# Rescaled inverse iteration, with its linear term computed on GpSimd and the loop handshakes between PE, Vector, Scalar and GpSimd rearranged

A Trainium2 kernel in raw Bass, reviewed for correctness before it was run.

## The reference

~~~python
import numpy as np
import jax
import jax.numpy as jnp
def _softmax(x, axis=-1):
    return jax.nn.softmax(x, axis=axis)
def _gelu(x):
    return jax.nn.gelu(x, approximate=True)
def _silu(x):
    return jax.nn.silu(x)
def _sigmoid(x):
    return jax.nn.sigmoid(x)
def _layernorm(x, axis=-1, eps=1e-05):
    m = jnp.mean(x, axis=axis, keepdims=True)
    v = jnp.var(x, axis=axis, keepdims=True)
    return (x - m) / jnp.sqrt(v + eps)
def _scatter_add(tgt, idx, src, axis=0):
    return tgt.at[idx].add(src)
def _segment_sum(src, seg, n):
    return jax.ops.segment_sum(src, seg, n)
kernel_name = 'mk_decoder_postln_d1_seqx_r8_4365b9'
def setup_inputs(seed: int=0):
    np.random.seed(seed)
    _w = jnp.asarray
    def _rec_inputs():
        import jax
        import jax.numpy as jnp
        _rk = jax.random.key(seed)
        x = -0.0003929 + 0.9999 * jax.random.normal(jax.random.fold_in(_rk, 1), (8, 128, 128), jnp.float32)
        _lenS = 128 - jax.random.randint(jax.random.fold_in(_rk, 7), (8,), 0, max(1, 128 // 4) + 1, jnp.int32)
        _lenS2 = 77 - jax.random.randint(jax.random.fold_in(_rk, 8), (8,), 0, max(1, 77 // 4) + 1, jnp.int32)
        _ctx_1024P = jax.random.normal(jax.random.fold_in(_rk, 11), (8, 16, 128), jnp.float32)
        _ctx_1024c = jax.random.dirichlet(jax.random.fold_in(_rk, 511), 0.3 * jnp.ones((16,), jnp.float32), (8, 77))
        _ctx_1024t = jnp.einsum('bsk,bkd->bsd', _ctx_1024c, _ctx_1024P)
        _ctx_1024t = _ctx_1024t * jax.lax.rsqrt(jnp.mean(jnp.square(_ctx_1024t)) + 1e-12) * 0.953939
        ctx_1024 = -3.05549e-07 + 0.0199987 * (_ctx_1024t + 0.3 * jax.random.normal(jax.random.fold_in(_rk, 611), (8, 77, 128), jnp.float32))
        return (x, ctx_1024)
    x, ctx_1024 = _rec_inputs()
    def _L0_attn_setup():
        import jax, jax.numpy as jnp
        import numpy as np
        H = 16
        DH = 64
        M = 32
        ITERS = 6
        K = 13
        def moore_penrose_inverse(a, iters=ITERS):
            a_abs = jnp.abs(a)
            col = a_abs.sum(axis=-1)
            row = a_abs.sum(axis=-2)
            z = jnp.swapaxes(a, -1, -2) / (jnp.max(col) * jnp.max(row))
            I = jnp.eye(a.shape[-1], dtype=a.dtype)
            for _ in range(iters):
                az = a @ z
                z = 0.25 * z @ (13 * I - az @ (15 * I - az @ (7 * I - az)))
            return z
        key = jax.random.key(seed)
        k1, k2, k3, k4 = jax.random.split(key, 4)
        b, n, dim = (4, 512, 128)
        inner = H * DH
        x = jax.random.normal(k1, (b, n, dim), dtype=jnp.float32)
        w_qkv = jax.random.normal(k2, (dim, 3 * inner), dtype=jnp.float32) * 0.02
        w_conv = jax.random.normal(k3, (H, 1, K, 1), dtype=jnp.float32) * 0.1
        w_fc = jax.random.normal(k4, (inner, dim), dtype=jnp.float32) * 0.02
        b_fc = jnp.zeros((dim,), dtype=jnp.float32)
        return {'x': x, 'w_qkv': w_qkv, 'w_conv': w_conv, 'w_fc': w_fc, 'b_fc': b_fc}
    _L0_attn_all = _L0_attn_setup()
    _L0_attn_in = {k: v for k, v in _L0_attn_all.items() if k in ('w_qkv', 'w_conv', 'w_fc', 'b_fc')}
    del _L0_attn_all
    def _L0_xattn_setup():
        import jax, jax.numpy as jnp
        import numpy as np
        E, T, H, F = (8, 256, 128, 512)
        key = jax.random.key(seed)
        k1, k2, k3 = jax.random.split(key, 3)
        x = jax.random.normal(k1, (E, T, H), dtype=jnp.float32)
        w1 = jax.random.normal(k2, (E, F, H), dtype=jnp.float32) * 0.02
        w2 = jax.random.normal(k3, (E, F, H), dtype=jnp.float32) * 0.02
        return {'x': x, 'w1': w1, 'w2': w2}
    _L0_xattn_all = _L0_xattn_setup()
    _L0_xattn_in = {k: v for k, v in _L0_xattn_all.items() if k in ()}
    del _L0_xattn_all
    def _L0_ffn_setup():
        import jax, jax.numpy as jnp
        import numpy as np
        NUM_EXPERTS = 8
        N_EMBD = 128
        D_FF = 4 * N_EMBD
        B, S = (4, 256)
        key = jax.random.key(seed)
        ks = jax.random.split(key, 6)
        x = jax.random.normal(ks[0], (B, S, N_EMBD), dtype=jnp.float32)
        gate_w = jax.random.normal(ks[1], (N_EMBD, NUM_EXPERTS), dtype=jnp.float32) * 0.02
        w1 = jax.random.normal(ks[2], (NUM_EXPERTS, N_EMBD, D_FF), dtype=jnp.float32) * 0.02
        b1 = jnp.zeros((NUM_EXPERTS, D_FF), dtype=jnp.float32)
        w2 = jax.random.normal(ks[3], (NUM_EXPERTS, D_FF, N_EMBD), dtype=jnp.float32) * 0.02
        b2 = jnp.zeros((NUM_EXPERTS, N_EMBD), dtype=jnp.float32)
        return {'x': x, 'gate_w': gate_w, 'w1': w1, 'b1': b1, 'w2': w2, 'b2': b2}
    _L0_ffn_all = _L0_ffn_setup()
    _L0_ffn_in = {k: v for k, v in _L0_ffn_all.items() if k in ('gate_w', 'w1', 'b1', 'w2', 'b2')}
    del _L0_ffn_all
    return {'x': x, 'ctx_1024': ctx_1024, 'L0_attn_w_qkv': _L0_attn_in['w_qkv'], 'L0_attn_w_conv': _L0_attn_in['w_conv'], 'L0_attn_w_fc': _L0_attn_in['w_fc'], 'L0_attn_b_fc': _L0_attn_in['b_fc'], 'L0_ffn_gate_w': _L0_ffn_in['gate_w'], 'L0_ffn_w1': _L0_ffn_in['w1'], 'L0_ffn_b1': _L0_ffn_in['b1'], 'L0_ffn_w2': _L0_ffn_in['w2'], 'L0_ffn_b2': _L0_ffn_in['b2']}
def reference(x, ctx_1024, L0_attn_w_qkv, L0_attn_w_conv, L0_attn_w_fc, L0_attn_b_fc, L0_ffn_gate_w, L0_ffn_w1, L0_ffn_b1, L0_ffn_w2, L0_ffn_b2):
    import jax
    import jax.numpy as jnp
    def _L0_attn_ref(x, w_qkv, w_conv, w_fc, b_fc):
        import jax, jax.numpy as jnp
        import numpy as np
        H = 16
        DH = 64
        M = 32
        ITERS = 6
        K = 13
        def moore_penrose_inverse(a, iters=ITERS):
            a_abs = jnp.abs(a)
            col = a_abs.sum(axis=-1)
            row = a_abs.sum(axis=-2)
            z = jnp.swapaxes(a, -1, -2) / (jnp.max(col) * jnp.max(row))
            I = jnp.eye(a.shape[-1], dtype=a.dtype)
            for _ in range(iters):
                az = a @ z
                z = 0.25 * z @ (13 * I - az @ (15 * I - az @ (7 * I - az)))
            return z
        b, n, dim = x.shape
        scale = DH ** (-0.5)
        qkv = x @ w_qkv
        q, k, v = jnp.split(qkv, 3, axis=-1)
        split_heads = lambda t: t.reshape(b, n, H, DH).transpose(0, 2, 1, 3)
        q, k, v = (split_heads(q) * scale, split_heads(k), split_heads(v))
        l = n // M
        q_l = q.reshape(b, H, M, l, DH).sum(axis=3) / l
        k_l = k.reshape(b, H, M, l, DH).sum(axis=3) / l
        sim1 = jnp.einsum('bhid,bhjd->bhij', q, k_l)
        sim2 = jnp.einsum('bhid,bhjd->bhij', q_l, k_l)
        sim3 = jnp.einsum('bhid,bhjd->bhij', q_l, k)
        attn1 = jax.nn.softmax(sim1, axis=-1)
        attn2 = jax.nn.softmax(sim2, axis=-1)
        attn3 = jax.nn.softmax(sim3, axis=-1)
        attn2_inv = moore_penrose_inverse(attn2)
        out = attn1 @ attn2_inv @ (attn3 @ v)
        res = jax.lax.conv_general_dilated(out, w_conv, window_strides=(1, 1), padding=((K // 2, K // 2), (0, 0)), feature_group_count=H, dimension_numbers=('NCHW', 'OIHW', 'NCHW'))
        out = out + res
        out = out.transpose(0, 2, 1, 3).reshape(b, n, H * DH)
        out = out @ w_fc + b_fc
        return out
    def _L0_xattn_ref(x, w1, w2):
        import jax, jax.numpy as jnp
        import numpy as np
        E, T, H, F = (8, 256, 128, 512)
        h = jnp.einsum('eth,efh->etf', x, w1)
        a = jax.nn.gelu(h, approximate=True)
        return jnp.einsum('etf,efh->eth', a, w2)
    def _L0_ffn_ref(x, gate_w, w1, b1, w2, b2):
        import jax, jax.numpy as jnp
        import numpy as np
        NUM_EXPERTS = 8
        N_EMBD = 128
        D_FF = 4 * N_EMBD
        B, S = (4, 256)
        Bb, Ss, D = x.shape
        x_flat = x.reshape(-1, D)
        router_logits = x_flat @ gate_w
        router_probs = jax.nn.softmax(router_logits, axis=-1)
        expert_idx = jnp.argmax(router_probs, axis=-1)
        expert_w = jnp.take_along_axis(router_probs, expert_idx[:, None], axis=1)[:, 0]
        out = jnp.zeros_like(x_flat)
        for e in range(NUM_EXPERTS):
            h = jax.nn.gelu(x_flat @ w1[e] + b1[e], approximate=False)
            y = h @ w2[e] + b2[e]
            sel = expert_idx == e
            out = out + jnp.where(sel, expert_w, 0.0)[:, None] * y
        return out.reshape(Bb, Ss, D)
    x = _layernorm(x + _L0_attn_ref(x, L0_attn_w_qkv, L0_attn_w_conv, L0_attn_w_fc, L0_attn_b_fc), axis=-1)
    x = _layernorm(x + _L0_xattn_ref(x, ctx_1024, ctx_1024), axis=-1)
    x = _layernorm(x + _L0_ffn_ref(x, L0_ffn_gate_w, L0_ffn_w1, L0_ffn_b1, L0_ffn_w2, L0_ffn_b2), axis=-1)
    return x
_drawn_inputs = setup_inputs
def setup_inputs(seed=0):
    import zlib
    import numpy as np
    out = dict(_drawn_inputs(seed))
    spreads = {'L0_attn_b_fc': (0.0, 0.1), 'L0_ffn_b1': (0.0, 0.8), 'L0_ffn_b2': (0.0, 0.474)}
    factors = {'L0_attn_w_qkv': 3.92,
     'L0_attn_w_conv': 8.0,
     'L0_attn_w_fc': 3.918,
     'L0_ffn_gate_w': 3.067,
     'L0_ffn_w1': 6.172,
     'L0_ffn_w2': 5.602}
    for name, (base, spread) in spreads.items():
        noise = np.random.default_rng([zlib.crc32(name.encode()), seed]).standard_normal(out[name].shape)
        drawn = base * np.exp(spread * noise) if base else spread * noise
        out[name] = jnp.asarray(drawn.astype(out[name].dtype))
    for name, factor in factors.items():
        out[name] = (out[name] * factor).astype(out[name].dtype)
    return out
~~~

## The kernel before

This version passed the check below.

Parts that the change does not touch are left out, as marked.

~~~python
from contextlib import ExitStack
import concourse.bass as bass
from concourse import mybir
F32 = mybir.dt.float32
U32 = mybir.dt.uint32
ALU = mybir.AluOpType
ACT = mybir.ActivationFunctionType
AX_X = mybir.AxisListType.X
P = 128
B, N, D = 8, 128, 128
H, DH = 16, 64
M = 32
L = N // M
ITERS = 6
K = 13
S = 77
E, F = 8, 512
FK = F // P
PAIRS = H // 2
HG = H // 4
GROUPS = B * HG
CH = 4
GC = GROUPS // CH
RING = 3
PV_BANKS = (1, 2, 5)
QM_BANKS = (6, 7, 0)
CT_BANKS = (7, 0, 3, 4)
NB = B * N // P + E - 1
EPS = 1e-5
BANK = 512
QKL_BANKS = (6, 7, 0, 1, 4, 5, 6, 7)
WT_BANKS = (4, 5, 0, 1, 6, 7)
GG_VECTOR = (5, 7, 9, 11, 13, 15)
U_VECTOR = (0, 2)
U_SCALAR = (1, 3, 4, 5, 6, 7)
GG_SCALAR = tuple(h for h in range(H) if h not in GG_VECTOR)
ROW = D + 2
NS = 4
LOADS = ((NS, 6), (0, NS), (6, NB))
POWERS = NB - 2
SKEW = 4
NO_ROW = 2048.0
W1_SLOTS, B2_SLOTS = 8, 8
HB = B // 2
DE = D + E + 1
ROUND = 1.5 * 2.0 ** 30
EARLY = 4
XA_BANK = (6, 4)
def cubic_factors():
    r = 4.0
    for _ in range(60):
        r -= (((r - 7) * r + 15) * r - 13) / ((3 * r - 14) * r + 15)
    return r, r - 7, 13 / r
ROOT, QB, QA = cubic_factors()
def program(nc, x, ctx_in, w_qkv, w_conv, w_fc, b_fc, gate_w, w1, b1, w2, b2, out):
    ctx = ExitStack()
    with ctx:
        def sb(name, shape, dtype=F32):
            return ctx.enter_context(nc.sbuf_tensor(name, shape, dtype))
        def sem(name):
            return ctx.enter_context(nc.semaphore(name))
        banks = ctx.enter_context(nc.psum_tensor("banks", [P, 8, BANK], F32))
        bank = [banks[:, i, :] for i in range(8)]
        ident = sb("ident", [P, P])
        eye_a = sb("eye_a", [P, M])
        ones = sb("ones", [1, P])
        x_sb = sb("x_sb", [P, B, D])
        xT = sb("xT", [P, B * N])
        wqkv = sb("wqkv", [P, 3 * H * DH])
        WT = sb("WT", [P, 3, PAIRS, D])
        wfc = sb("wfc", [P, PAIRS, D])
        NV = sb("NV", [P, H, D])
        qkl = sb("qkl", [P, PAIRS, 2, B * M])
        GG = sb("GG", [P, B, 2, H, M])
# ... lines 75 to 77 left out
        YT = sb("YT", [P, 2, BANK])
        A2 = sb("A2", [P, GROUPS, M])
        A2T = sb("A2T", [P, GROUPS, M])
        V = sb("V", [P, GROUPS, 2, M])
        MM = sb("MM", [P, GROUPS, 2, M])
        GB = sb("GB", [P, GROUPS, M])
# ... lines 84 to 107 left out
        U = gg_flat[:, 4096:8192].rearrange("p (b g d) -> p b g d", b=B, g=HG)
        CT = A1[:].rearrange("p b h m -> p (b h m)").rearrange("p (b g n) -> p b g n", b=B, g=HG)
        W = A2T
        xTr = GB[:].rearrange("p g m -> p (g m)").rearrange("p (b n) -> p b n", b=B)
        R = E3
# ... lines 113 to 134 left out
        Q = WT[:].rearrange("p w a d -> p (w a d)")[:, 0:GROUPS * M].rearrange("p (g m) -> p g m", g=GROUPS)
        in_x, in_wq, in_wk, in_wv = sem("in_x"), sem("in_wq"), sem("in_wk"), sem("in_wv")
        in_wfc, in_ctx, in_taps, in_bfc = sem("in_wfc"), sem("in_ctx"), sem("in_taps"), sem("in_bfc")
        in_ffn, in_b1, taps_out, in_T = sem("in_ffn"), sem("in_b1"), sem("taps_out"), sem("in_T")
        zero_done, ident_ready, const_ready = sem("zero_done"), sem("ident_ready"), sem("const_ready")
        taps_zero, taps_rev, taps_ready, xb_ready = (sem("taps_zero"), sem("taps_rev"), sem("taps_ready"),
                                                     sem("xb_ready"))
# ... lines 142 to 148 left out
        GG_mm, GG_scalar, GG_vector = sem("GG_mm"), sem("GG_scalar"), sem("GG_vector")
        peak_ready, peak_mm, cinv_ready, c_mm, c_ready = (sem("peak_ready"), sem("peak_mm"), sem("cinv_ready"),
                                                          sem("c_mm"), sem("c_ready"))
        P0_mm, W0_ready = sem("P0_mm"), sem("W0_ready")
        ctxT_mm, ctxT_ready, b1T_ready = sem("ctxT_mm"), sem("ctxT_ready"), sem("b1T_ready")
        NV_mm, NV_ready = sem("NV_mm"), sem("NV_ready")
        sim1_mm, sim1_shift, exp1_done, rsum1, A1_ready = (sem("sim1_mm"), sem("sim1_shift"), sem("exp1_done"),
                                                           sem("rsum1"), sem("A1_ready"))
        sim3_mm, max3_ready, exp3_done, rsum3, attn3_ready = (sem("sim3_mm"), sem("max3_ready"), sem("exp3_done"),
                                                              sem("rsum3"), sem("attn3_ready"))
        E3T_mm, E3T_ready, YT_mm, YT_ready = sem("E3T_mm"), sem("E3T_ready"), sem("YT_mm"), sem("YT_ready")
        R_mm, R_ready = sem("R_mm"), sem("R_ready")
        CT_mm, CT_ready = sem("CT_mm"), sem("CT_ready")
        PV_mm, MM_ready, Q_ready, QM_mm, V_ready = (sem("PV_mm"), sem("MM_ready"), sem("Q_ready"), sem("QM_mm"),
                                                    sem("V_ready"))
        U_mm, U_vector, U_scalar = sem("U_mm"), sem("U_vector"), sem("U_scalar")
        attn_mm, var_ready, std_ready, x1_ready = sem("attn_mm"), sem("var_ready"), sem("std_ready"), sem("x1_ready")
        x1T_mm, x1T_ready, cs_mm, gx_ready, xa_mm = (sem("x1T_mm"), sem("x1T_ready"), sem("cs_mm"), sem("gx_ready"),
                                                     sem("xa_mm"))
        x2_ready, res_ready, gsum_ready, gwc_ready = sem("x2_ready"), sem("res_ready"), sem("gsum_ready"), sem("gwc_ready")
        ctxg_mm, ctxe_ready, nmr_ready = sem("ctxg_mm"), sem("ctxe_ready"), sem("nmr_ready")
        gate_scaled, gate_exp, weight_ready = sem("gate_scaled"), sem("gate_exp"), sem("weight_ready")
        counting_ready, slot_no_ready, chosen_ready, sorted_mm = (sem("counting_ready"), sem("slot_no_ready"),
# ... lines 172 to 183 left out
                                                               sem("slot_std"), sem("rows_sent"))
        w1_in = [sem(f"w1_in{n}") for n in range(W1_SLOTS)]
        b2_in = [sem(f"b2_in{n}") for n in range(B2_SLOTS)]
        padded = nc.dram_tensor("padded_taps", (H, 2 * P - 1), F32)
        xs_dram = nc.dram_tensor("sorted_tokens", (NB * P, ROW), F32)
        toeplitz = bass.AP(padded, 0, [[1, P], [2 * P - 1, H], [1, N]])
        cols = {}
        at = 0
        for name, n in (("mx2", GROUPS), ("rs2", GROUPS), ("cs", GROUPS), ("rows", GROUPS), ("peak", 2), ("pk", 2),
                        ("prod", 1), ("cinv", 1), ("c", 1), ("mx1", B * H), ("rs1", B * H), ("nm3", B * HG),
                        ("s3", B * HG), ("r3", B * HG), ("bn", 6 * NB), ("mv", 2 * NB), ("sd", NB), ("rstd", NB),
                        ("mhalf", 1), ("pos", 1),
                        ("gmx", B), ("nm", HB), ("grs", B), ("gp", B * E), ("gs", B * E), ("nmr", B), ("gsm", B),
                        ("gm0", (1 + 2 * HB) * E), ("gm1", (1 + 2 * HB) * E), ("tri", E * E),
                        ("nb0", E), ("nb", E), ("start", E), ("base", E), ("cum", 2 * E), ("room", E), ("move", E),
                        ("carry", (1 + HB) * E), ("over", HB * E),
                        ("slots", HB * E), ("slot", B), ("bexp", NB)):
            cols[name] = (at, n)
            at += n
        assert at <= 1440
        def stat(name, lo=0, n=None):
            a, k = cols[name]
            return st[:, a + lo:a + lo + (k if n is None else n)]
        steps = ITERS * CH
        def ring(k):
            return slice(GC * (k % RING), GC * (k % RING) + GC)
        def expert_numbers(engine, lo, hi):
            _, values = nc.values_load_multi_w_load_instructions(expert_u[0:1, lo:hi], engines=[engine], min_val=0,
# ... lines 212 to 221 left out
        def GG_stored(h):
            if h in GG_VECTOR:
                return GG_vector, GG_VECTOR.index(h) + 1
            return GG_scalar, GG_SCALAR.index(h) + 1
        def quad(q):
            return slice(M * q, M * (q + 1))
        block = ctx.enter_context(nc.Block())
        @block.sync
        def _(sp):
# ... lines 231 to 236 left out
            sp.dma_start(ctxn[:], ctx_in.rearrange("b s d -> s b d")).then_inc(in_ctx, 16)
            sp.dma_start(bfc, b_fc.rearrange("(a d) -> a d", a=1).broadcast_to([P, D])).then_inc(in_bfc, 16)
            sp.dma_start(b1n, b1.rearrange("e (k p) -> (e k) p", k=FK)).then_inc(in_b1, 16)
            sp.wait_ge(taps_ready, 1)
# ... lines 241 to 279 left out
        def _(pool):
# ... lines 281 to 285 left out
            nc.gpsimd.memset(ident[:], 0.0).then_inc(zero_done, 1)
            pool.wait_ge(zero_done, 1)
            nc.gpsimd.affine_select(out=ident[:], in_=ident[:], compare_op=ALU.not_equal, fill=1.0, base=0,
                                    pattern=[[-1, P]], channel_multiplier=1).then_inc(ident_ready, 1)
            nc.gpsimd.memset(tapr[:], 0.0).then_inc(taps_zero, 1)
            nc.gpsimd.memset(ones[:], 1.0).then_inc(const_ready, 1)
            for e in range(E):
                nc.gpsimd.memset(prio[:, e:e + 1], float(E - e)).then_inc(const_ready, 1)
            nc.gpsimd.memset(before[:], 1.0).then_inc(route_const, 1)
            nc.gpsimd.memset(ones_pp[:], 1.0).then_inc(route_const, 1)
            nc.gpsimd.memset(below[:], 0.0).then_inc(route_const, 1)
            for j in range(NB):
                nc.gpsimd.memset(block_no[:, j:j + 1], float(P * j)).then_inc(route_const, 1)
            pool.wait_ge(route_const, 3 + NB)
            nc.gpsimd.affine_select(out=before[:], in_=before[:], compare_op=ALU.is_gt, fill=0.0, base=0,
                                    pattern=[[1, P]], channel_multiplier=-1).then_inc(route_const, 1)
            for e in range(1, E):
                nc.gpsimd.memset(below[:, e, 0:e], 1.0).then_inc(route_const, 1)
            pool.wait_ge(taps_zero, 1)
            pool.wait_ge(in_taps, 16)
            first = P - 1 - K // 2
            nc.gpsimd.tensor_copy(tapr[:, first:first + K], taps[:, ::-1]).then_inc(taps_rev, 1)
            pool.wait_ge(taps_rev, 1)
            nc.gpsimd.tensor_scalar(tapr[:, P - 1:P], tapr[:, P - 1:P], 1.0, None, ALU.add).then_inc(taps_ready, 1)
            pool.wait_ge(ident_ready, 1)
            for q in range(4):
                eye = ident[quad(q), quad(q)]
                nc.gpsimd.tensor_scalar(eye_a[quad(q), :], eye, QA, None, ALU.mult).then_inc(const_ready, 1)
            pool.wait_ge(const_ready, 1 + E + 4)
            nc.gpsimd.tensor_copy(res[:, 0:D], ident[:]).then_inc(res_ready, 1)
            nc.gpsimd.memset(res[:, DE - 1:DE], 1.0 / D).then_inc(res_ready, 1)
            pool.wait_ge(xT_ready, 2)
            nc.gpsimd.tensor_copy(xTr, xT[:].rearrange("p (b n) -> p b n", b=B)[:, :, ::-1]).then_inc(xTr_ready, 1)
            pool.wait_ge(in_bfc, 16)
            nc.gpsimd.tensor_tensor(xb[:], x_sb[:], bfc.unsqueeze(1).broadcast_to([P, B, D]), ALU.add
                                    ).then_inc(xb_ready, 1)
            pool.wait_ge(c_ready, 1)
            for n in range(2):
                nc.gpsimd.tensor_scalar(V[:, 16 * n:16 * n + 16, 1, :], A2[:, 16 * n:16 * n + 16], stat("c"), None,
                                        ALU.mult).then_inc(W0_ready, 1)
            for b in range(B):
                pool.wait_ge(rsum3, b + 1)
                nc.gpsimd.tensor_tensor(E3[:, b], E3[:, b], stat("r3", HG * b, HG).unsqueeze(2)
                                        .broadcast_to([P, HG, N]), ALU.mult).then_inc(attn3_ready, 1)
                pool.wait_ge(rsum1, b + 1)
                nc.gpsimd.tensor_tensor(A1[:, b], A1[:, b], stat("rs1", H * b, H).unsqueeze(2)
                                        .broadcast_to([P, H, M]), ALU.mult).then_inc(A1_ready, 1)
            pool.wait_ge(QM_mm, steps)
            nc.gpsimd.memset(xs, 0.0).then_inc(xs_zero, 1)
            pool.wait_ge(counting_ready, 1)
            for n in range(NS):
                nc.gpsimd.tensor_scalar(slot_no[:, P * n:P * n + P], counting[:], float(P * n), None, ALU.add
                                        ).then_inc(slot_no_ready, 1)
            pool.wait_ge(pos_ready, 1)
            for b in range(B):
                nc.gpsimd.tensor_scalar(x2e[:, b, D + 1:ROW], stat("pos"), float(N * b) - NO_ROW, None, ALU.add
                                        ).then_inc(number_ready, 1)
            pool.wait_ge(minus_half, 1)
            def deviation(n):
                lo = HB * (n % 2)
                pool.wait_ge(var_ready, n + 1)
                nc.gpsimd.tensor_tensor(stat("rstd", lo, HB), stat("sd", lo, HB), stat("mhalf").broadcast_to([P, HB]),
                                        ALU.pow).then_inc(std_ready, 1)
            def sort_rows(n, lo, hi):
                pool.wait_ge(x2_ready, hi)
                pool.wait_ge(weight_ready, n + 1)
                pool.wait_ge(slot_ready, n + 1)
                for b in range(lo, hi):
                    nc.gpsimd.indirect_dma_start(out=xs_dram.ap(),
                                                 out_offset=bass.IndirectOffsetOnAxis(slot_u[:, b:b + 1], 0),
                                                 in_=x2e[:, b, :], in_offset=None).then_inc(xs_sent, 16)
            for n in range(3):
                deviation(n)
            pool.wait_ge(xs_cleared, 16)
            pool.wait_ge(number_ready, B)
            sort_rows(0, 0, 2)
            deviation(3)
            sort_rows(0, 2, HB)
            sort_rows(1, HB, B)
            def slot_deviation(j):
                pool.wait_ge(slot_var, j + 1)
                nc.gpsimd.tensor_tensor(stat("rstd", j, 1), stat("sd", j, 1), stat("mhalf"), ALU.pow
                                        ).then_inc(slot_rstd, 1)
            slot_deviation(0)
            for j in range(NB):
                if j + 1 < POWERS:
                    slot_deviation(j + 1)
                pool.wait_ge(number_ready, B + (2 if j < 6 else 3))
                pool.wait_ge(ys_ready, j + 1)
                nc.gpsimd.indirect_dma_start(out=out.rearrange("b n d -> (b n) d"),
                                             out_offset=bass.IndirectOffsetOnAxis(number_u[:, j:j + 1], 0),
# ... lines 377 to 379 left out
        def _(pe):
# ... lines 381 to 398 left out
            def landmarks(p):
# ... lines 400 to 403 left out
                if p >= 6:
                    pe.wait_ge(qkl_even if p % 2 == 0 else qkl_odd, 1)
                for w in range(2):
                    i = mm(bank[QKL_BANKS[p]][:, 256 * w:256 * w + 256], wqkv[:, 1024 * w + P * p:1024 * w + P * p + P],
# ... lines 408 to 444 left out
            def peaks():
# ... lines 446 to 448 left out
                i.then_inc(peak_mm, 1)
            def scale():
                pe.wait_ge(const_ready, 1)
                pe.wait_ge(cinv_ready, 1)
                mm(bank[3][:, 256:257], ones[:], stat("cinv")[0:1, :], start=True, stop=True).then_inc(c_mm, 1)
            def head_values(n, first, second):
                for p in range(4 * n, 4 * n + 4):
# ... lines 456 to 473 left out
            def squares(n):
                for g in range(16 * n, 16 * n + 16):
                    for q in range(4):
                        t = A2T[quad(q), g, :]
                        i = mm(bank[3 + n][quad(q), M * (g % 16):M * (g % 16) + M], t, t, start=True, stop=True)
                i.then_inc(P0_mm, 1)
            def first_of(k, n, q):
                g = GC * (k % RING) + n
                return mm(bank[PV_BANKS[k % RING]][quad(q), 64 * n:64 * n + 64], V[quad(q), g, 0, :], V[quad(q), g],
                          start=True, stop=True)
            def second_of(k, n, q):
                g = GC * (k % RING) + n
                return mm(bank[QM_BANKS[k % RING]][quad((q + 2) % 4), 64 * n:64 * n + 64], Q[quad(q), g, :],
                          MM[quad(q), g], start=True, stop=True)
            def first_product(k):
                for n in range(GC):
                    for q in range(4):
                        i = first_of(k, n, q)
                i.then_inc(PV_mm, 1)
            def both_products(k):
                for n in range(GC):
                    for q in range(4):
                        i = first_of(k + 2, n, q)
                    for q in range(4):
                        j = second_of(k, n, q)
                i.then_inc(PV_mm, 1)
                j.then_inc(QM_mm, 1)
            def convolution(b):
                for h in range(H):
                    i = mm(bank[CT_BANKS[b % 4]][quad(h % 4), N * (h // 4):N * (h // 4) + N], A1[:, b, h, :], Tt[:, h, :],
                           start=True, stop=True)
                i.then_inc(CT_mm, 1)
            pe.wait_ge(in_wfc, 16)
# ... lines 507 to 515 left out
            for s in range(B + 5):
# ... lines 517 to 527 left out
                               xT[:, N * s:N * s + N], start=True, stop=True)
                    i.then_inc(sim3_mm, 1)
                if s == 0:
                    scale()
                    pe.wait_ge(NV_ready, 1)
                    pe.wait_ge(in_b1, 16)
                    small_transposes()
                if s == 1:
                    pe.wait_ge(A2T_ready, 1)
                    pe.wait_ge(c_ready, 1)
                    squares(0)
                if s == 2:
                    pe.wait_ge(ctxT_ready, 1)
                    head_values(1, 0, 4)
                if s == 3:
                    pe.wait_ge(NV_ready, 2)
                    squares(1)
                    pe.wait_ge(b1T_ready, 1)
                if 3 <= s < B + 3:
# ... lines 547 to 559 left out
                if s >= 5:
                    b = s - 5
                    pe.wait_ge(YT_ready, b + 1)
                    if b < 2:
                        pe.wait_ge(V_ready, 2 * (b + 1))
                    if b >= 2:
                        pe.wait_ge(R_ready, b - 1)
                    for h in range(H):
                        i = mm(bank[3 + b % 2][quad(h % 4), P * (h // 4):P * (h // 4) + P],
                               YT[:, b % 2, M * h:M * h + M], NV[:, h, :], start=True, stop=True)
                    i.then_inc(R_mm, 1)
                if s == B + 1:
                    pe.wait_ge(sim1_shift, B)
                    pe.wait_ge(V_ready, 2)
                    pe.wait_ge(W0_ready, 1)
                    first_product(0)
# ... lines 576 to 579 left out
            pe.wait_ge(in_T, 16)
            for b in range(B):
                pe.wait_ge(A1_ready, b + 1)
                if b in (2, 3):
                    pe.wait_ge(R_ready, B + b - 3)
                if b >= 4:
                    pe.wait_ge(CT_ready, b - 3)
                convolution(b)
            pe.wait_ge(CT_ready, 6)
            with pe.Fori(1, steps // RING + 1) as r:
                for i in range(RING):
                    pe.wait_ge(V_ready, RING * r + i)
                    pe.wait_ge(Q_ready, 1).then_inc(Q_ready, -1)
                    both_products(i)
            def U_stored(b):
                if b in U_VECTOR:
                    return U_vector, U_VECTOR.index(b) + 1
                return U_scalar, U_SCALAR.index(b) + 1
            def values(b):
                if b == 3:
                    pe.wait_ge(CT_ready, B)
                if b >= 4:
                    pe.wait_ge(*U_stored(b - 4))
                for g in range(HG):
                    for q in range(4):
                        i = mm(bank[b % 4][quad(q), D * g:D * g + D], W[quad(q), HG * b + g, :],
                               R[quad(q), b, g, :], start=True, stop=True)
                i.then_inc(U_mm, 1)
            def attention_output(b):
# ... lines 609 to 614 left out
            halves = (range(0, B // 2), range(B // 2, B))
            pe.wait_ge(V_ready, steps + CH)
            pe.wait_ge(R_ready, B)
            for b in halves[0]:
# ... lines 619 to 737 left out
        def _(act):
# ... lines 739 to 750 left out
            for n in range(2, 6):
                weights_transposed(n)
                if n in (4, 5):
                    i = n - 4
                    act.wait_ge(sim2_shift, i + 1)
                    nc.scalar.activation(A2[:, 16 * i:16 * i + 16], A2[:, 16 * i:16 * i + 16], ACT.Exp,
                                         scale=DH ** -0.5 / L / L).then_inc(sim2_exp, 1)
            for h in GG_SCALAR:
                act.wait_ge(GG_mm, h + 1)
# ... lines 760 to 769 left out
                nc.scalar.copy(ctxT[:, 4 * n:4 * n + 4, :],
                               bank[7 * n][:, 0:4 * S].rearrange("p (a s) -> p a s", a=4)).then_inc(ctxT_ready, 1)
            def small_transposes():
                contexts(1)
                nc.scalar.copy(counting[:], bank[7][:, BANK - P:BANK]).then_inc(counting_ready, 1)
                nc.scalar.mul(gwc, bank[7][:, BANK - P - E:BANK - P], -1.0 / D).then_inc(gsum_ready, 1)
                nc.scalar.copy(b1T[:], bank[7][:, 4 * S:4 * S + E * FK]).then_inc(b1T_ready, 1)
            def first_P(n):
                act.wait_ge(P0_mm, n + 1)
                act.wait_ge(c_ready, 1)
                nc.scalar.activation(V[:, 16 * n:16 * n + 16, 0, :],
                                     bank[3 + n][:].rearrange("p (g m) -> p g m", g=16),
                                     ACT.Copy, scale=stat("c")).then_inc(V_ready, 2)
            head_values(0, 4, 7)
            contexts(0)
            for s in range(B + 5):
                if 4 <= s < B + 4:
                    act.wait_ge(YT_mm, s - 3)
                    nc.scalar.copy(YT[:, (s - 4) % 2, :], bank[0][:]).then_inc(YT_ready, 1)
                if s < B:
                    act.wait_ge(sim1_shift, s + 1)
                    nc.scalar.activation(A1[:, s], A1[:, s], ACT.Exp, scale=DH ** -0.5 / L).then_inc(exp1_done, 1)
                    act.wait_ge(max3_ready, s + 1)
                    for g in range(HG):
                        nc.scalar.activation(E3[:, s, g, :], bank[5 + s % 2][:, N * g:N * g + N], ACT.Exp,
                                             bias=stat("nm3", HG * s + g, 1), scale=DH ** -0.5 / L,
                                             accum_out=stat("s3", HG * s + g, 1)).then_inc(exp3_done, 1)
                if s == 0:
# ... lines 798 to 806 left out
                    nc.scalar.copy(R[:, b], bank[3 + b % 2][:].rearrange("p (g d) -> p g d", g=HG)).then_inc(R_ready, 1)
            for b in range(B):
                act.wait_ge(CT_mm, b + 1)
                nc.scalar.copy(CT[:, b], bank[CT_BANKS[b % 4]][:].rearrange("p (g n) -> p g n", g=HG)).then_inc(CT_ready, 1)
            for k in range(steps):
                act.wait_ge(QM_mm, k + 1)
                ps = bank[QM_BANKS[k % RING]][:].rearrange("p (g w m) -> p g w m", g=GC, w=2)
                if k >= steps - CH:
                    c = k % CH
                    nc.scalar.mul(W[:, GC * c:GC * c + GC, :], ps[:, :, 1, :], 0.25).then_inc(V_ready, 1)
                else:
                    act.wait_ge(MM_ready, k + 2)
                    nc.scalar.mul(V[:, ring(k + CH)], ps, 0.25).then_inc(V_ready, 1)
            def values(b):
                act.wait_ge(U_mm, b + 1)
                nc.scalar.copy(U[:, b], bank[b % 4][:].rearrange("p (g d) -> p g d", g=HG)).then_inc(U_scalar, 1)
            def transposed(n, done, ready):
                act.wait_ge(done, n + 1)
                nc.scalar.copy(xTn[:, BANK * n:BANK * n + BANK], bank[n][:]).then_inc(ready, 1)
            def context_gelu(n):
                act.wait_ge(cs_mm, n + 1)
                nc.scalar.activation(gx[:, 4 * n:4 * n + 4, :], bank[2 + n][0:S, :].rearrange("p (b n) -> p b n", b=4),
# ... lines 829 to 834 left out
            def second_norm(n):
                for b in range(HB * n, HB * n + HB):
                    nc.scalar.activation(x2[:, b, :], xa_of(b)[:, 0:D], ACT.Identity, bias=stat("nmr", b, 1),
                                         scale=stat("rstd", b, 1)).then_inc(x2_ready, 1)
            def gate_weights(n):
                act.wait_ge(gate_scaled, n + 1)
# ... lines 841 to 850 left out
            def squares():
                act.wait_ge(gates_read, 2)
                nc.scalar.mul(stat("nm").rearrange("p (k b) -> p k b", k=2), xa(1)[:, :, :, DE - 1], -1.0).then_inc(ac, 1)
                act.wait_ge(ac, 3)
                for b in range(HB, B):
# ... lines 856 to 893 left out
        def _(dve):
# ... lines 895 to 916 left out
            for i in range(2):
# ... lines 918 to 923 left out
                v.tensor_tensor(A2[:, g], A2[:, g], stat("rs2", 16 * i, 16).unsqueeze(2).broadcast_to([P, 16, M]),
                                ALU.mult).then_inc(A2_ready, 1)
            def GG_copy(h):
                dve.wait_ge(GG_mm, h + 1)
# ... lines 928 to 947 left out
            settle()
            v.reciprocal(stat("cinv")[0:1, :], stat("prod")[0:1, :]).then_inc(cinv_ready, 1)
            for s in range(B + 3):
                if s == 1:
# ... lines 952 to 954 left out
                if s < B:
                    ps = bank[1 + s % 2][:].rearrange("p (h m) -> p h m", h=H)
                    dve.wait_ge(sim1_mm, s + 1)
                    step(v.tensor_reduce(stat("mx1", H * s, H), ps, AX_X, ALU.max))
                    dve.wait_ge(sim3_mm, s + 1)
                    step(v.tensor_reduce(stat("nm3", HG * s, HG),
                                         bank[5 + s % 2][:].rearrange("p (g n) -> p g n", g=HG), AX_X, ALU.max))
                    settle()
                    v.tensor_tensor(A1[:, s], ps, stat("mx1", H * s, H).unsqueeze(2).broadcast_to([P, H, M]),
                                    ALU.subtract).then_inc(sim1_shift, 1)
                    v.tensor_scalar(stat("nm3", HG * s, HG), stat("nm3", HG * s, HG), -DH ** -0.5 / L, None,
                                    ALU.mult).then_inc(max3_ready, 1)
                if s == 0:
                    dve.wait_ge(c_mm, 1)
                    v.tensor_copy(stat("c"), bank[3][:, 256:257]).then_inc(c_ready, 1)
                if 3 <= s:
                    b = s - 3
                    dve.wait_ge(E3T_mm, b + 1)
                    if b >= 2:
                        dve.wait_ge(YT_mm, b - 1)
                    v.tensor_copy(E3T[:, b % 2, :], bank[7][:]).then_inc(E3T_ready, 1)
                if 1 <= s < B + 1:
                    b = s - 1
                    dve.wait_ge(exp3_done, HG * (b + 1))
                    v.reciprocal(stat("r3", HG * b, HG), stat("s3", HG * b, HG)).then_inc(rsum3, 1)
                    dve.wait_ge(exp1_done, b + 1)
                    step(v.tensor_reduce(stat("rs1", H * b, H), A1[:, b], AX_X, ALU.add))
                    settle()
                    v.reciprocal(stat("rs1", H * b, H), stat("rs1", H * b, H)).then_inc(rsum1, 1)
            dve.wait_ge(route_const, 3 + NB + 1)
            step(v.tensor_reduce(stat("pos"), before[:], AX_X, ALU.add))
            settle()
            v.tensor_scalar(stat("pos"), stat("pos"), -1.0, float(N - 1), ALU.mult, ALU.add).then_inc(pos_ready, 1)
            dve.wait_ge(const_ready, 1 + E + 4)
            for k in range(steps):
                g = ring(k)
                if k >= CH:
                    dve.wait_ge(V_ready, k + 1)
                else:
                    dve.wait_ge(V_ready, 2 * (k // 2 + 1))
                    dve.wait_ge(W0_ready, k // 2 + 1)
                step(v.scalar_tensor_tensor(out=GB[:, g], in0=V[:, g, 0, :], scalar=QB,
                                            in1=eye_a[:].unsqueeze(1).broadcast_to([P, GC, M]),
                                            op0=ALU.mult, op1=ALU.add))
                dve.wait_ge(PV_mm, k + 1)
                if k >= RING:
                    dve.wait_ge(QM_mm, k - RING + 1)
                pv = bank[PV_BANKS[k % RING]]
                v.scalar_tensor_tensor(out=MM[:, g].rearrange("p g w m -> p (g w m)"),
                                       in0=V[:, g].rearrange("p g w m -> p (g w m)"), scalar=ROOT,
                                       in1=pv[:], op0=ALU.mult, op1=ALU.subtract).then_inc(MM_ready, 1)
                if k == 0:
                    settle()
                    dve.wait_ge(MM_ready, 1)
                    dve.wait_ge(V_ready, CH)
                    dve.wait_ge(W0_ready, 2)
                    step(v.tensor_copy(V[:, ring(RING)], V[:, GC * RING:GC * RING + GC]))
                settle()
                v.tensor_tensor(Q[:, g, :], GB[:, g], pv[:].rearrange("p (g w m) -> p g w m", g=GC, w=2)[:, :, 0, :],
                                ALU.add).then_inc(Q_ready, 1)
            for b in U_VECTOR:
                dve.wait_ge(U_mm, b + 1)
                v.tensor_copy(U[:, b], bank[b % 4][:].rearrange("p (g d) -> p g d", g=HG)).then_inc(U_vector, 1)
            def variance(n, rows):
                lo = HB * (n % 2)
                for b in range(lo, lo + HB):
                    step(v.bn_stats(stat("bn", 6 * b, 6), rows(b)))
# ... lines 1022 to 1024 left out
                settle()
                v.tensor_scalar(stat("sd", lo, HB), mean_var(lo)[:, :, 1], EPS, None, ALU.add).then_inc(var_ready, 1)
            def mean_var(lo):
                return stat("mv", 2 * lo, 2 * HB).rearrange("p (b w) -> p b w", w=2)
            def first_norm(n):
# ... lines 1030 to 1036 left out
                for b in range(lo, lo + HB):
                    v.tensor_scalar(x1[:, b, :], y[:, b, :], stat("mv", 2 * b, 1), stat("rstd", b, 1),
                                    ALU.subtract, ALU.mult).then_inc(x1_ready, 1)
            he = [P, HB, E]
            def half(name, n, k=1):
# ... lines 1042 to 1064 left out
            def squares_scaled():
                dve.wait_ge(squares_ready, HB)
                v.tensor_scalar(half("sd", 1), half("sd", 1), 1.0 / D, EPS, ALU.mult, ALU.add).then_inc(var_ready, 1)
            def shift_and_scale(n):
                dve.wait_ge(std_ready, 3 + n)
                v.tensor_tensor(grid(half("gs", n, E)), grid(half("gp", n, E)),
                                half("rstd", n).unsqueeze(2).broadcast_to(he), ALU.mult).then_inc(gate_scaled, 1)
                if n == 0:
                    v.scalar_tensor_tensor(out=half("nmr", 0), in0=mean_var(0)[:, :, 0], scalar=-1.0,
                                           in1=half("rstd", 0), op0=ALU.mult, op1=ALU.mult).then_inc(nmr_ready, 1)
                else:
                    v.tensor_tensor(half("nmr", 1), stat("nm"), half("rstd", 1), ALU.mult).then_inc(nmr_ready, 1)
            def token_weights(n):
                dve.wait_ge(gate_exp, n + 1)
# ... lines 1079 to 1140 left out
            def other_experts():
# ... lines 1142 to 1157 left out
                settle()
                v.tensor_scalar(expert_u[:, EARLY:], bexp, float(E - 1), None, ALU.min).then_inc(expert_ready, 1)
            def choose(lo, hi):
                for b in range(lo, hi):
                    v.tensor_scalar(chosen[b], slot_no, stat("slot", b, 1), None, ALU.is_equal).then_inc(chosen_ready, 1)
            dve.wait_ge(xb_ready, 1)
            first_norm(0)
# ... lines 1165 to 1187 left out
            def numbers_taken(lo, hi):
                v.tensor_scalar(number_u[:, lo:hi], xs[:, lo:hi, D + 1], NO_ROW, None, ALU.add).then_inc(number_ready, 1)
            def rows_loaded(n):
                dve.wait_ge(xs_loaded[n], 16)
# ... lines 1192 to 1196 left out
            def spread(j):
# ... lines 1198 to 1200 left out
                settle()
                v.tensor_scalar(stat("sd", j, 1), stat("mv", 2 * j + 1, 1), EPS, None, ALU.add).then_inc(slot_var, 1)
            def normed(j):
                if j < POWERS:
# ... lines 1205 to 1209 left out
                v.tensor_scalar(ys[:, j, :], yt[:, j % 4, :], stat("mv", 2 * j, 1), stat("rstd", j, 1),
                                ALU.subtract, ALU.mult).then_inc(ys_ready, 1)
            dve.wait_ge(sorted_mm, 2)
            v.tensor_copy(xsT[:, 2:4, :], bank[3][:, 0:2 * P].rearrange("p (j t) -> p j t", j=2)).then_inc(xsT_early[1], 1)
# ... lines 1214 to 1233 left out
INS = ["x", "ctx_1024", "L0_attn_w_qkv", "L0_attn_w_conv", "L0_attn_w_fc", "L0_attn_b_fc", "L0_ffn_gate_w",
       "L0_ffn_w1", "L0_ffn_b1", "L0_ffn_w2", "L0_ffn_b2"]
def kernel(**inputs):
# ... lines 1237 to 1241 left out
    for name in INS:
        a = np.ascontiguousarray(inputs[name])
        arrays["in_" + name] = a
        args.append(nc.dram_tensor("in_" + name, a.shape, mybir.dt.from_np(a.dtype), kind="ExternalInput").ap())
    args.append(nc.dram_tensor("out_x", (B, N, D), F32, kind="ExternalOutput").ap())
# ... lines 1247 to 1250 left out
~~~

## The change

The pseudo-inverse iteration stores P divided by QB, so the quadratic factor becomes P² + P + constant and its linear part is a plain add. That add moves from the Vector engine to GpSimd, which runs it ahead under a new semaphore, GB_ready, and takes one instruction and most settles off the Vector chain. The tensor engine's loop drops its register-valued wait on V_ready, because the Vector engine now waits for V before it publishes Q. The decrement of Q_ready rides on the first matmul of each trip, so the PE stream carries one plain wait per trip.

~~~diff
--- before.py
+++ after.py
@@ -51,8 +51,9 @@
     for _ in range(60):
         r -= (((r - 7) * r + 15) * r - 13) / ((3 * r - 14) * r + 15)
     return r, r - 7, 13 / r
 ROOT, QB, QA = cubic_factors()
+ROOT_S, ONE_S, STEP_S = ROOT / QB, QA / QB ** 2, 0.25 * QB ** 3
 def program(nc, x, ctx_in, w_qkv, w_conv, w_fc, b_fc, gate_w, w1, b1, w2, b2, out):
     ctx = ExitStack()
     with ctx:
         def sb(name, shape, dtype=F32):
@@ -158,8 +159,9 @@
                                                               sem("rsum3"), sem("attn3_ready"))
         E3T_mm, E3T_ready, YT_mm, YT_ready = sem("E3T_mm"), sem("E3T_ready"), sem("YT_mm"), sem("YT_ready")
         R_mm, R_ready = sem("R_mm"), sem("R_ready")
         CT_mm, CT_ready = sem("CT_mm"), sem("CT_ready")
+        GB_ready = sem("GB_ready")
         PV_mm, MM_ready, Q_ready, QM_mm, V_ready = (sem("PV_mm"), sem("MM_ready"), sem("Q_ready"), sem("QM_mm"),
                                                     sem("V_ready"))
         U_mm, U_vector, U_scalar = sem("U_mm"), sem("U_vector"), sem("U_scalar")
         attn_mm, var_ready, std_ready, x1_ready = sem("attn_mm"), sem("var_ready"), sem("std_ready"), sem("x1_ready")
@@ -189,9 +191,9 @@
         toeplitz = bass.AP(padded, 0, [[1, P], [2 * P - 1, H], [1, N]])
         cols = {}
         at = 0
         for name, n in (("mx2", GROUPS), ("rs2", GROUPS), ("cs", GROUPS), ("rows", GROUPS), ("peak", 2), ("pk", 2),
-                        ("prod", 1), ("cinv", 1), ("c", 1), ("mx1", B * H), ("rs1", B * H), ("nm3", B * HG),
+                        ("prod", 1), ("cinv", 1), ("c", 1), ("cs0", 1), ("mx1", B * H), ("rs1", B * H), ("nm3", B * HG),
                         ("s3", B * HG), ("r3", B * HG), ("bn", 6 * NB), ("mv", 2 * NB), ("sd", NB), ("rstd", NB),
                         ("mhalf", 1), ("pos", 1),
                         ("gmx", B), ("nm", HB), ("grs", B), ("gp", B * E), ("gs", B * E), ("nmr", B), ("gsm", B),
                         ("gm0", (1 + 2 * HB) * E), ("gm1", (1 + 2 * HB) * E), ("tri", E * E),
@@ -309,9 +311,9 @@
             nc.gpsimd.tensor_scalar(tapr[:, P - 1:P], tapr[:, P - 1:P], 1.0, None, ALU.add).then_inc(taps_ready, 1)
             pool.wait_ge(ident_ready, 1)
             for q in range(4):
                 eye = ident[quad(q), quad(q)]
-                nc.gpsimd.tensor_scalar(eye_a[quad(q), :], eye, QA, None, ALU.mult).then_inc(const_ready, 1)
+                nc.gpsimd.tensor_scalar(eye_a[quad(q), :], eye, ONE_S, None, ALU.mult).then_inc(const_ready, 1)
             pool.wait_ge(const_ready, 1 + E + 4)
             nc.gpsimd.tensor_copy(res[:, 0:D], ident[:]).then_inc(res_ready, 1)
             nc.gpsimd.memset(res[:, DE - 1:DE], 1.0 / D).then_inc(res_ready, 1)
             pool.wait_ge(xT_ready, 2)
@@ -329,8 +331,18 @@
                                         .broadcast_to([P, HG, N]), ALU.mult).then_inc(attn3_ready, 1)
                 pool.wait_ge(rsum1, b + 1)
                 nc.gpsimd.tensor_tensor(A1[:, b], A1[:, b], stat("rs1", H * b, H).unsqueeze(2)
                                         .broadcast_to([P, H, M]), ALU.mult).then_inc(A1_ready, 1)
+            for k in range(steps):
+                if k >= CH:
+                    pool.wait_ge(V_ready, k + 1)
+                else:
+                    pool.wait_ge(V_ready, 2 * (k // 2 + 1))
+                if k >= RING:
+                    pool.wait_ge(MM_ready, k - RING + 2)
+                P_part = V[:, GC * k:GC * k + GC, 0, :] if k < CH else V[:, ring(k), 0, :]
+                nc.gpsimd.tensor_tensor(GB[:, ring(k)], P_part, eye_a[:].unsqueeze(1).broadcast_to([P, GC, M]), ALU.add
+                                        ).then_inc(GB_ready, 1)
             pool.wait_ge(QM_mm, steps)
             nc.gpsimd.memset(xs, 0.0).then_inc(xs_zero, 1)
             pool.wait_ge(counting_ready, 1)
             for n in range(NS):
@@ -490,11 +502,14 @@
                     for q in range(4):
                         i = first_of(k, n, q)
                 i.then_inc(PV_mm, 1)
             def both_products(k):
+                pe.wait_ge(Q_ready, 1)
                 for n in range(GC):
                     for q in range(4):
                         i = first_of(k + 2, n, q)
+                        if n == 0 and q == 0:
+                            i.then_inc(Q_ready, -1)
                     for q in range(4):
                         j = second_of(k, n, q)
                 i.then_inc(PV_mm, 1)
                 j.then_inc(QM_mm, 1)
@@ -533,9 +548,9 @@
                     pe.wait_ge(in_b1, 16)
                     small_transposes()
                 if s == 1:
                     pe.wait_ge(A2T_ready, 1)
-                    pe.wait_ge(c_ready, 1)
+                    pe.wait_ge(c_ready, 2)
                     squares(0)
                 if s == 2:
                     pe.wait_ge(ctxT_ready, 1)
                     head_values(1, 0, 4)
@@ -585,12 +600,10 @@
                 if b >= 4:
                     pe.wait_ge(CT_ready, b - 3)
                 convolution(b)
             pe.wait_ge(CT_ready, 6)
-            with pe.Fori(1, steps // RING + 1) as r:
+            with pe.Fori(0, steps // RING):
                 for i in range(RING):
-                    pe.wait_ge(V_ready, RING * r + i)
-                    pe.wait_ge(Q_ready, 1).then_inc(Q_ready, -1)
                     both_products(i)
             def U_stored(b):
                 if b in U_VECTOR:
                     return U_vector, U_VECTOR.index(b) + 1
@@ -775,12 +788,12 @@
                 nc.scalar.mul(gwc, bank[7][:, BANK - P - E:BANK - P], -1.0 / D).then_inc(gsum_ready, 1)
                 nc.scalar.copy(b1T[:], bank[7][:, 4 * S:4 * S + E * FK]).then_inc(b1T_ready, 1)
             def first_P(n):
                 act.wait_ge(P0_mm, n + 1)
-                act.wait_ge(c_ready, 1)
+                act.wait_ge(c_ready, 2)
                 nc.scalar.activation(V[:, 16 * n:16 * n + 16, 0, :],
                                      bank[3 + n][:].rearrange("p (g m) -> p g m", g=16),
-                                     ACT.Copy, scale=stat("c")).then_inc(V_ready, 2)
+                                     ACT.Copy, scale=stat("cs0")).then_inc(V_ready, 2)
             head_values(0, 4, 7)
             contexts(0)
             for s in range(B + 5):
                 if 4 <= s < B + 4:
@@ -812,12 +825,13 @@
                 act.wait_ge(QM_mm, k + 1)
                 ps = bank[QM_BANKS[k % RING]][:].rearrange("p (g w m) -> p g w m", g=GC, w=2)
                 if k >= steps - CH:
                     c = k % CH
-                    nc.scalar.mul(W[:, GC * c:GC * c + GC, :], ps[:, :, 1, :], 0.25).then_inc(V_ready, 1)
+                    nc.scalar.mul(W[:, GC * c:GC * c + GC, :], ps[:, :, 1, :], STEP_S).then_inc(V_ready, 1)
                 else:
                     act.wait_ge(MM_ready, k + 2)
-                    nc.scalar.mul(V[:, ring(k + CH)], ps, 0.25).then_inc(V_ready, 1)
+                    act.wait_ge(GB_ready, k + 2)
+                    nc.scalar.mul(V[:, ring(k + CH)], ps, STEP_S).then_inc(V_ready, 1)
             def values(b):
                 act.wait_ge(U_mm, b + 1)
                 nc.scalar.copy(U[:, b], bank[b % 4][:].rearrange("p (g d) -> p g d", g=HG)).then_inc(U_scalar, 1)
             def transposed(n, done, ready):
@@ -966,8 +980,9 @@
                                     ALU.mult).then_inc(max3_ready, 1)
                 if s == 0:
                     dve.wait_ge(c_mm, 1)
                     v.tensor_copy(stat("c"), bank[3][:, 256:257]).then_inc(c_ready, 1)
+                    v.tensor_scalar(stat("cs0"), bank[3][:, 256:257], 1.0 / QB, None, ALU.mult).then_inc(c_ready, 1)
                 if 3 <= s:
                     b = s - 3
                     dve.wait_ge(E3T_mm, b + 1)
                     if b >= 2:
@@ -992,25 +1007,26 @@
                     dve.wait_ge(V_ready, k + 1)
                 else:
                     dve.wait_ge(V_ready, 2 * (k // 2 + 1))
                     dve.wait_ge(W0_ready, k // 2 + 1)
-                step(v.scalar_tensor_tensor(out=GB[:, g], in0=V[:, g, 0, :], scalar=QB,
-                                            in1=eye_a[:].unsqueeze(1).broadcast_to([P, GC, M]),
-                                            op0=ALU.mult, op1=ALU.add))
                 dve.wait_ge(PV_mm, k + 1)
                 if k >= RING:
                     dve.wait_ge(QM_mm, k - RING + 1)
                 pv = bank[PV_BANKS[k % RING]]
                 v.scalar_tensor_tensor(out=MM[:, g].rearrange("p g w m -> p (g w m)"),
-                                       in0=V[:, g].rearrange("p g w m -> p (g w m)"), scalar=ROOT,
+                                       in0=V[:, g].rearrange("p g w m -> p (g w m)"), scalar=ROOT_S,
                                        in1=pv[:], op0=ALU.mult, op1=ALU.subtract).then_inc(MM_ready, 1)
                 if k == 0:
                     settle()
                     dve.wait_ge(MM_ready, 1)
                     dve.wait_ge(V_ready, CH)
                     dve.wait_ge(W0_ready, 2)
+                    dve.wait_ge(GB_ready, 1)
                     step(v.tensor_copy(V[:, ring(RING)], V[:, GC * RING:GC * RING + GC]))
-                settle()
+                if k == 0:
+                    settle()
+                dve.wait_ge(GB_ready, k + 1)
+                dve.wait_ge(V_ready, k + 3)
                 v.tensor_tensor(Q[:, g, :], GB[:, g], pv[:].rearrange("p (g w m) -> p g w m", g=GC, w=2)[:, :, 0, :],
                                 ALU.add).then_inc(Q_ready, 1)
             for b in U_VECTOR:
                 dve.wait_ge(U_mm, b + 1)
~~~

## The check

The check is the build for the chip, then a run in the instruction-level simulator with its race detector on. The run must end, and the outputs must be finite and agree with the reference within bounds. The ways it can end:

A. it passes
B. a data race: two accesses to the same memory (SBUF, PSUM or DRAM) that nothing orders, a PSUM bank conflict among them
C. a semaphore race: a wait that different increments can meet, or an increment or clear that is not ordered with a wait and can change what the wait sees
D. deadlock or hang: instructions wait on each other for ever, whether the build finds the cycle, the simulator stops, or the run times out
E. NaN or inf turns up in an output or on the way
F. wrong values: finite, but they differ from the reference by more than the check allows
G. a read of memory that was never written or still holds another tile's data, or an access out of bounds
H. the build refuses the kernel: no space, an operand or instruction that the hardware rules do not allow, or a check of the builder such as low-precision accumulation
I. the chip stops the program with an error

## The review, before the run

**Algebra, safe.** The cubic is (r − x)(x² + QB·x + QA). With V0 = P/QB:
- Q = (P² + QB·P + QA)/QB².
- MM = ((r − P)/QB)·V.
- The product carries 1/QB³, and `STEP_S = 0.25 * QB ** 3` removes it.

W keeps scale c, and P starts from `cs0` = c/QB. QB is about −2.9, so fp32 range is no concern.

**Statistics columns, safe.** They sum to 1203, under 1440. `cs0` is written before the second c_ready. PE (before reusing bank 3) and ACT both wait for 2. GpSimd needs only `c` and waits for 1.

**GB, safe.**
- It aliases `xTr`. GpSimd reaches its loop after rsum1 = 8, which DVE raises after sim1_mm = 8. From the shapes, sim1 appears to be the only reader of xTr; its code is left out.
- GB[k] overwrites GB[k−3]. `pool.wait_ge(MM_ready, k - RING + 2)` means MM[k−2] is done, and Q[k−3] precedes it on DVE.
- The old code already relied on a later DVE increment covering an earlier DVE read, when ACT overwrote V on MM_ready alone.
- Q[k] waits for GB_ready k+1.

**V, safe apart from the handshake.**
- ACT step k overwrites ring(k+1). It waits for MM_ready k+2 and GB_ready k+2, and PE's first_of(k+1) ran in trip k−1.
- At k = 0 the copy into ring 0 waits for GB_ready 1, PV_mm 1 and MM_ready 1.
- For k = 3 GpSimd reads the original chunk 3, which the ring never overwrites.

**Counts and deadlock, safe.**
- V_ready ends at 28, and the largest new DVE wait is 26.
- GB_ready ends at 24, and the largest wait is 24.
- Q[k] needs ACT k−2, which needs trip k−2, MM[k−1] and GB[k−1]. All are earlier, so there is no cycle.
- PE still runs 8 × 3 = 24 trips. The surplus first_of(24) and first_of(25) read initialised V, as before.

**PSUM, safe if Q_ready is sound.** Trip k reuses the PV bank of step k−1, which Q[k−1] finished with. It reuses the QM bank that ACT k−3 read, which V_ready ≥ k+3 covers through DVE.

**Settles, safe.** After k = 0, Q reads only GB and PSUM, both covered by cross-engine waits.

**Q_ready, the place that deserves the least trust.** The old line was `pe.wait_ge(Q_ready, 1).then_inc(Q_ready, -1)`. The wait took its token as part of itself, so wait k+1 could pass only on Q[k+1].

The new code does `pe.wait_ge(Q_ready, 1)` and later `i.then_inc(Q_ready, -1)` on the first matmul. That decrement fires when the matmul completes. The Trainium skill's PSUM page says the sequencer waits for earlier instructions to be dispatched, not completed.

Nothing in the loop makes PE wait for that completion before it meets the next `pe.wait_ge(Q_ready, 1)`:
1. Q[k] raises the count to 1 and wait k passes.
2. Matmul (k, 0) is issued and its −1 is pending.
3. The other 63 matmuls follow, then wait k+1. If the −1 has not landed, the old token meets it.

So wait k+1 can be met by either of two increments. No path through another engine closes this: Q[k+1] needs PV_mm k+2 and V_ready k+4, both of which end in trip k−1, not trip k.

The removed `pe.wait_ge(V_ready, RING * r + i)` raises the stakes. Q_ready is now PE's only guard for Q, MM, V and both PSUM rings. Sixty-three matmuls make an early pass unlikely in time, so values would probably be right. A detector that reasons about order rather than timing has grounds to object.

The kernel's `step`/`settle` pairs suggest that same-engine program order is not taken as completion here. The doubt left is whether the detector treats a PE decrement as ordered before a later PE wait.

Chances: A 37%, B 7%, C 46%, D 3%, E 1%, F 2%, G 1%, H 2%, I 1%.

Forecast: C.

## The result

The version failed with a semaphore race.

~~~text
SemaphoreRace: PE (I-1691) waits for semaphore $171 Q_ready >= 1 but is not ordered after PE (I-1627) (decremented it to 1), which can make it false again: on hardware the wait may pass before that, after it, or never.
~~~

## The repair

A later version passed the same check. Against the failing version:

~~~diff
--- before.py
+++ after.py
@@ -155,20 +155,20 @@
         NV_mm, NV_ready = sem("NV_mm"), sem("NV_ready")
         sim1_mm, sim1_shift, exp1_done, rsum1, A1_ready = (sem("sim1_mm"), sem("sim1_shift"), sem("exp1_done"),
                                                            sem("rsum1"), sem("A1_ready"))
         sim3_mm, max3_ready, exp3_done, rsum3, attn3_ready = (sem("sim3_mm"), sem("max3_ready"), sem("exp3_done"),
                                                               sem("rsum3"), sem("attn3_ready"))
         E3T_mm, E3T_ready, YT_mm, YT_ready = sem("E3T_mm"), sem("E3T_ready"), sem("YT_mm"), sem("YT_ready")
         R_mm, R_ready = sem("R_mm"), sem("R_ready")
         CT_mm, CT_ready = sem("CT_mm"), sem("CT_ready")
         GB_ready = sem("GB_ready")
-        PV_mm, MM_ready, Q_ready, QM_mm, V_ready = (sem("PV_mm"), sem("MM_ready"), sem("Q_ready"), sem("QM_mm"),
-                                                    sem("V_ready"))
+        PV_mm, MM_ready, QM_mm, V_ready = sem("PV_mm"), sem("MM_ready"), sem("QM_mm"), sem("V_ready")
+        Q_ready = [sem(f"Q_ready{n}") for n in range(RING)]
         U_mm, U_vector, U_scalar = sem("U_mm"), sem("U_vector"), sem("U_scalar")
         attn_mm, var_ready, std_ready, x1_ready = sem("attn_mm"), sem("var_ready"), sem("std_ready"), sem("x1_ready")
         x1T_mm, x1T_ready, cs_mm, gx_ready, xa_mm = (sem("x1T_mm"), sem("x1T_ready"), sem("cs_mm"), sem("gx_ready"),
                                                      sem("xa_mm"))
         x2_ready, res_ready, gsum_ready, gwc_ready = sem("x2_ready"), sem("res_ready"), sem("gsum_ready"), sem("gwc_ready")
         ctxg_mm, ctxe_ready, nmr_ready = sem("ctxg_mm"), sem("ctxe_ready"), sem("nmr_ready")
         gate_scaled, gate_exp, weight_ready = sem("gate_scaled"), sem("gate_exp"), sem("weight_ready")
         counting_ready, slot_no_ready, chosen_ready, sorted_mm = (sem("counting_ready"), sem("slot_no_ready"),
                                                                   sem("chosen_ready"), sem("sorted_mm"))
@@ -497,24 +497,24 @@
                 g = GC * (k % RING) + n
                 return mm(bank[QM_BANKS[k % RING]][quad((q + 2) % 4), 64 * n:64 * n + 64], Q[quad(q), g, :],
                           MM[quad(q), g], start=True, stop=True)
             def first_product(k):
                 for n in range(GC):
                     for q in range(4):
                         i = first_of(k, n, q)
                 i.then_inc(PV_mm, 1)
             def both_products(k):
-                pe.wait_ge(Q_ready, 1)
+                pe.wait_ge(Q_ready[k], 1)
                 for n in range(GC):
                     for q in range(4):
                         i = first_of(k + 2, n, q)
                         if n == 0 and q == 0:
-                            i.then_inc(Q_ready, -1)
+                            i.then_inc(Q_ready[k], -1)
                     for q in range(4):
                         j = second_of(k, n, q)
                 i.then_inc(PV_mm, 1)
                 j.then_inc(QM_mm, 1)
             def convolution(b):
                 for h in range(H):
                     i = mm(bank[CT_BANKS[b % 4]][quad(h % 4), N * (h // 4):N * (h // 4) + N], A1[:, b, h, :], Tt[:, h, :],
                            start=True, stop=True)
                 i.then_inc(CT_mm, 1)
@@ -1021,19 +1021,19 @@
                     dve.wait_ge(V_ready, CH)
                     dve.wait_ge(W0_ready, 2)
                     dve.wait_ge(GB_ready, 1)
                     step(v.tensor_copy(V[:, ring(RING)], V[:, GC * RING:GC * RING + GC]))
                 if k == 0:
                     settle()
                 dve.wait_ge(GB_ready, k + 1)
                 dve.wait_ge(V_ready, k + 3)
                 v.tensor_tensor(Q[:, g, :], GB[:, g], pv[:].rearrange("p (g w m) -> p g w m", g=GC, w=2)[:, :, 0, :],
-                                ALU.add).then_inc(Q_ready, 1)
+                                ALU.add).then_inc(Q_ready[k % RING], 1)
             for b in U_VECTOR:
                 dve.wait_ge(U_mm, b + 1)
                 v.tensor_copy(U[:, b], bank[b % 4][:].rearrange("p (g d) -> p g d", g=HG)).then_inc(U_vector, 1)
             def variance(n, rows):
                 lo = HB * (n % 2)
                 for b in range(lo, lo + HB):
                     step(v.bn_stats(stat("bn", 6 * b, 6), rows(b)))
                 settle()
                 for b in range(lo, lo + HB):
~~~

## Why

**The fault.** In the failing version a PE trip takes its token in two pieces. It waits with `pe.wait_ge(Q_ready, 1)`, and it gives the token back with `i.then_inc(Q_ready, -1)` on the trip's first matmul. The wait leaves the count as it was. The decrement lands only when that matmul completes, and nothing makes PE wait for that completion before it meets the next trip's `pe.wait_ge(Q_ready, 1)` on the same semaphore.

The message fits this pair by count. `GC` is 32 / 4 = 8, so `both_products` issues 8 × (4 + 4) = 64 matmuls after its wait. If each `mm` call is one instruction, the next trip's wait comes 64 places after the first matmul, and I-1691 − I-1627 = 64. The pair is then one trip's first matmul and the next wait in the unrolled body. Which pass of the loop it was is not shown.

"decremented it to 1" says the count stood at 2, so the next Q was already published. The code allows that. Q[k+1] waits for `PV_mm` k+2 and `V_ready` k+4, and both come from trip k−1 or earlier. The reported moment therefore need not have held a wrong value. The objection is that in another timing the old token, still waiting for its −1, could let wait k+1 pass before Q[k+1] exists.

**The repair.** `Q_ready = [sem(f"Q_ready{n}") for n in range(RING)]` gives each ring slot its own semaphore. Three lines then use it: `pe.wait_ge(Q_ready[k], 1)`, `i.then_inc(Q_ready[k], -1)` and `.then_inc(Q_ready[k % RING], 1)`. The next wait on trip k's semaphore is that of trip k+3, and by then the decrement is ordered:
1. Trip k's last matmul raises `QM_mm` to k+1, after its first matmul has completed.
2. ACT step k passes `act.wait_ge(QM_mm, k + 1)` and raises `V_ready` to k+5 (4 from `first_P`, then one per step).
3. DVE step k+2 passes `dve.wait_ge(V_ready, k + 3)`, which is k+5 there, and publishes Q[k+2].
4. PE passes wait k+2 on that token, and only then meets wait k+3.

This is a cure. The stale token can no longer reach a wait that it does not belong to. By the same chain two semaphores would not do: wait k+2 would share trip k's semaphore, and PE would reach it after wait k+1, which is not ordered after trip k (not run).

**What has nothing to do with it.** The rescaling (`ROOT_S`, `ONE_S`, `STEP_S`, `cs0`), the GpSimd add with `GB_ready`, the conditional `settle()` and the new loop bounds all stand in the version that passed. Removing `pe.wait_ge(V_ready, RING * r + i)` is not the cause either. At trip k+1 it asked for k+4, which ACT step k−1 supplies, so it says nothing of trip k.

Going back to `pe.wait_ge(Q_ready, 1).then_inc(Q_ready, -1)`, as in the earlier passing version, would probably also do (not run here).

**Not settled.** No run shows a wrong value. By the counts increments and decrements balance, so the "never" in the message has no visible path here.

## On a chip

It could do harm: a wait passed on the old token would let PE read `Q` and `MM` of the next step while Vector still writes them, and the V chunk that `first_of` takes while Scalar writes it, giving wrong values. This rests on the code and on the Trainium skill's PSUM and TensorE pages, by which the sequencer waits for dispatch, increments on engine instructions fire at completion, and the PE queue is 64 deep, as long as one trip's 64 matmuls if each takes one entry and no separate weight load stands between them. How often it would happen is not shown.

## The review in hindsight

The review chose the right letter and named the cause. The deciding step was to ask when the −1 lands, and then to look for any path that brings trip k's completion back to PE before wait k+1: "No path through another engine closes this: Q[k+1] needs PV_mm k+2 and V_ready k+4, both of which end in trip k−1, not trip k." The message names that same pair, a PE decrement and the PE wait that follows it.

One unsupported step is the sentence "Sixty-three matmuls make an early pass unlikely in time". It was not checked against the TensorE queue depth. A trip issues 64 matmuls and the queue holds 64 entries, so, if each matmul takes one entry, the distance alone does not show that the first has completed when the sequencer reaches the next wait.

The review also left open whether a PE decrement counts as ordered before a later PE wait. The version before the change hung the decrement on the wait itself, which was a hint that the place of the decrement mattered.

## What to carry to other kernels

When a decrement moves from a wait onto an engine instruction, it lands at that instruction's completion, so, unless something orders that completion first, the next wait on the same semaphore can still see the old token, even on the same engine. For each consuming wait, find the chain that orders the previous decrement before it, and count which trip each link really comes from. If the chain closes only some trips later, one repair is to rotate enough semaphores that no wait meets one whose decrement is still open, and to check each wait against its chain again; here three passed the check.
